# A change to a kernel

A Trainium2 kernel in raw Bass. Each change is traced through the code before it is run; then its result is given, and at the end why.

## The inputs

From the reference program:

~~~python
kernel_name = 'mk_seq_postln_d1_jaxref_r8_00c926'
~~~

The reference program's inputs, by name, type and shape:

~~~text
L0_attn_src: float32 [4, 1024, 128]
L0_attn_ln1_g: float32 [128]
L0_attn_ln1_b: float32 [128]
L0_attn_ln2_g: float32 [128]
L0_attn_ln2_b: float32 [128]
L0_attn_W1: float32 [128, 512]
L0_attn_b1: float32 [512]
L0_attn_W2: float32 [512, 128]
L0_attn_b2: float32 [128]
L0_ffn_w_q: float32 [128, 2048]
L0_ffn_bn_gamma: float32 [2048]
L0_ffn_bn_beta: float32 [2048]
L0_ffn_keys: float32 [8, 32, 2, 128]
L0_ffn_down_embed: float32 [1024, 128]
L0_ffn_up_embed: float32 [1024, 128]
~~~

## The kernel

This version passes the check below. Parts that the changes do not touch are left out, as marked.

~~~python
from contextlib import ExitStack
import concourse.bass as bass
from concourse import mybir
ALU = mybir.AluOpType
ACT = mybir.ActivationFunctionType
AX_X = mybir.AxisListType.X
F32 = mybir.dt.float32
BF16 = mybir.dt.bfloat16
F16 = mybir.dt.float16
P = 128
HEADS = 16
DH = 8
W = 32
WIN = 3 * W
GROUPS = 4
BLOCKS = P // W
VW = DH + 1
FF = 512
FC = FF // P
PK_HEADS = 8
KEYS = 32
TOPK = 8
EXPERTS = KEYS * KEYS
EC = EXPERTS // P
PH = 2 * PK_HEADS
EPS = 1e-5
TERMS = 4
CANDS = 28
GROUP = KEYS // 4
QB = 3
Q_SPLIT = (slice(0, 3 * QB), slice(3 * QB, PH))
MASKED = -1e30
SLACK = 2.0 ** -21
TABLES = "natural_log_exp_and_others"
def attention_and_product_keys(nc, x, x_wrapped, ln1_g, ln1_b, ln2_g, ln2_b, w1, b1, w2, b2, w_q, w_qT,
                               gamma, beta, keysT, downT, up, out):
    tokens = x.shape[0]
    NT = tokens // P
    NQ = NT // 4
    TB = 8
    PAIRS = NT // 2
    with ExitStack() as ctx:
        def sb(name, shape, dt=F32):
            return ctx.enter_context(nc.sbuf_tensor(name, shape, dt))
        def sem(name):
            return ctx.enter_context(nc.semaphore(name))
        def two(name, shape, dt=F32):
            return [sb(f"{name}{p}", shape, dt) for p in range(2)]
        def two_sems(name):
            return [sem(f"{name}{p}") for p in range(2)]
        ps = ctx.enter_context(nc.psum_tensor("ps", [P, 8, 512], F32))
        ident = sb("ident", [P, P])
        ident_bf = sb("ident_bf", [P, P], BF16)
        ones = sb("ones", [P, P])
        zeros = sb("zeros", [P, P + 1], BF16)
        minus_half = sb("minus_half", [P, 16])
        fold4 = sb("fold4", [P, W])
        spread4 = sb("spread4", [W, P])
        quadrant = sb("quadrant", [P, 4])
        head16 = sb("head16", [P, HEADS])
        head_in_group = sb("head_in_group", [P, 4])
        band = sb("band", [W, WIN])
        mask = sb("mask", [P, TB * BLOCKS * WIN], BF16)
        ln1_g_all = sb("ln1_g_all", [P, P])
        ln1_b_all = sb("ln1_b_all", [P, P])
        ln2_g_all = sb("ln2_g_all", [P, P])
# ... lines 67 to 71 left out
        wq_sb = sb("wq_sb", [P, PH * P])
        wqT_sb = sb("wqT_sb", [P, PH, P])
# ... lines 74 to 77 left out
        up_sb = sb("up_sb", [P, EC, P])
        xT = sb("xT", [P, W + tokens + W])
        kept = sb("kept", [P, tokens])
        own_x = two("own_x", [P, P])
        early = sb("early", [P, 4 * EXPERTS])
        windows = [early[:, p * EXPERTS:p * EXPERTS + GROUPS * (P + 2 * W)].rearrange("p (g j) -> p g j", g=GROUPS)
                   for p in range(2)]
        queries = [early[:, 2 * EXPERTS + p * FF:2 * EXPERTS + (p + 1) * FF].rearrange("p (b h i) -> p b h i", b=BLOCKS, h=4)
                   for p in range(2)]
        v_raw = two("v_raw", [WIN, BLOCKS, P])
        v_ones = two("v_ones", [WIN, BLOCKS, HEADS, VW])
        x_tile = two("x_tile", [P, P])
        row_max = two("row_max", [P, GROUPS * BLOCKS])
        SCORES = GROUPS * BLOCKS * WIN
        arena = sb("arena", [P, 4 * SCORES + GROUPS * BLOCKS * P])
# ... lines 93 to 95 left out
            "p (b i) -> p b i", b=BLOCKS) for g in range(GROUPS)]
        rdenom = two("rdenom", [P, 8])
        heads_out = two("heads_out", [P, GROUPS, BLOCKS, DH])
        x_all = arena[:, 0:tokens].rearrange("p (n a d) -> p n a d", a=4, d=P)
        x4 = two("x4", [P, 4, P])
        r1_x1 = sb("r1_x1", [P, 4, 4, P])
        r1 = [r1_x1[:, q] for q in range(2)]
        x1 = [r1_x1[:, 2 + q] for q in range(2)]
        x1_b2 = two("x1_b2", [P, 4, P])
        x_lnb = two("x_lnb", [P, 4, P])
        x1T = sb("x1T", [P, 4 * P])
        hidT = sb("hidT", [P, FC, 4 * P])
        r2 = sb("r2", [P, 4, P])
        y2 = sb("y2", [P, 4, P])
        x3 = two("x3", [P, 4, P + 1])
        stats = sb("stats", [P, 12, 6])
        moments = sb("moments", [P, 12, 2])
        var_eps = sb("var_eps", [P, 12])
        rstd = sb("rstd", [P, 12])
        second_moment = sb("second_moment", [P, P + 1])
        prod = sb("prod", [P, PH, P])
        q_mean = sb("q_mean", [P, PH])
        q_mean2 = sb("q_mean2", [P, PH])
        q_var = sb("q_var", [P, PH])
# ... lines 120 to 129 left out
        top_rel = sb("top_rel", [P, PH, TOPK])
# ... lines 131 to 133 left out
        best_exp = two("best_exp", [P, PK_HEADS, TOPK])
        z = sb("z", [P, PK_HEADS])
        rz = two("rz", [P, PK_HEADS])
        limits = two("limits", [P, PK_HEADS, 8])
        rel_exp = two("rel_exp", [P, PH, KEYS])
        def halves(flat):
            return [flat[:, p * EXPERTS:(p + 1) * EXPERTS] for p in range(2)]
        left = [v.rearrange("p (i h l) -> p i h l", i=KEYS, h=PK_HEADS) for v in halves(wqT_sb[:].rearrange("p a d -> p (a d)"))]
# ... lines 142 to 146 left out
                     for p in range(2)]
        blocks_flat = [arena[:, p * 4 * EXPERTS:(p + 1) * 4 * EXPERTS].rearrange("p (q x) -> p q x", q=4) for p in range(2)]
        act = [early[:, p * EXPERTS:(p + 1) * EXPERTS] for p in range(2)]
        gated = halves(prod[:].rearrange("p a d -> p (a d)"))
        out_tile = two("out_tile", [P, P])
        stats4 = sb("stats4", [P, 6])
        mom4 = sb("mom4", [P, 2])
# ... lines 154 to 158 left out
        consts_ready = sem("consts_ready")
        band_ready = sem("band_ready")
        band_spread = sem("band_spread")
        mask_ready = sem("mask_ready")
        x4_in = two_sems("x4_in")
        x_all_in = [sem(f"x_all_in{n}") for n in range(NQ)]
        a_transposed = sem("a_transposed")
        a_copied = sem("a_copied")
        v_in = two_sems("v_in")
        x_in = two_sems("x_in")
        operands_ready = sem("operands_ready")
        windows_ready = sem("windows_ready")
        v_ready = sem("v_ready")
        scores_done = sem("scores_done")
        max_done = sem("max_done")
# ... lines 174 to 181 left out
        r1_done = sem("r1_done")
# ... lines 183 to 232 left out
        edges_done = sem("edges_done")
# ... lines 234 to 250 left out
        N_WEIGHTS = 15
        block = ctx.enter_context(nc.Block())
        def need(eng, s, n):
            if not isinstance(n, int) or n > 0:
                eng.wait_ge(s, n)
        def hold(eng):
            eng.sem_inc(seq, 1)
        def over_pairs(eng, n, body):
            body(0, True, False)
            with eng.Fori(1, n - 1) as i:
                body(i, False, False)
            body(n - 1, False, True)
        def bcast(ap, dim, n):
            wide = ap.unsqueeze(dim)
            return wide.broadcast_to([n if d == dim else size for d, size in enumerate(wide.shape)])
        def stretch(ap, n):
            return ap.broadcast_to(list(ap.shape[:-1]) + [n])
        def have(t):
            return not isinstance(t, int) or 0 <= t < NT
        def over_tiles(eng, body):
# ... lines 271 to 274 left out
            for i in (PAIRS - 2, PAIRS - 1, PAIRS):
                body(i)
        def tok(t, n=P):
            return bass.ds(t * P, n)
        @block.sync
        def _(sp):
            for n in range(NQ):
                sp.dma_start(x_all[:, n], x[n * 512:(n + 1) * 512, :].rearrange("(a p) d -> p a d", p=P)
                             ).then_inc(x_all_in[n], 16)
            def load_weights():
                row = lambda v: v.rearrange("(a d) -> a d", a=1).broadcast_to([P, P])
                for dst, src in (
                    (ln1_g_all[:], row(ln1_g)), (ln1_b_all[:], row(ln1_b)), (ln2_g_all[:], row(ln2_g)),
                    (ln2_b_all[:], row(ln2_b)), (b2_all[:], row(b2)),
                    (b1_col[:], b1), (w1_sb[:], w1), (w2_sb[:], w2.rearrange("(c p) d -> p c d", p=P)),
                    (wq_sb[:], w_q), (wqT_sb[:], w_qT), (keysT_sb[:], keysT), (gamma_sb[:], gamma), (beta_sb[:], beta),
                    (downT_sb[:], downT), (up_sb[:], up),
                ):
                    sp.dma_start(dst, src).then_inc(weights_in, 16)
            def b1_loads(i, first, last):
                for p in range(2):
                    t = 2 * i + p
                    need(sp, v_ready, t - 1)
                    for b in range(BLOCKS):
                        sp.dma_start(v_raw[p][:, b, :], x_wrapped[bass.ds(t * P + b * W, WIN), :]).then_inc(v_in[p], 16)
                    need(sp, r1_done, t - 1)
                    sp.dma_start(x_tile[p][:], x[tok(t), :]).then_inc(x_in[p], 16)
                if first:
                    load_weights()
            over_pairs(sp, PAIRS, b1_loads)
            def b2_loads(i, first, last):
                for q in range(2):
                    n = 2 * i + q
                    need(sp, xlnb_ready, n - 1)
                    sp.dma_start(x4[q][:], x[bass.ds(n * 512, 512), :].rearrange("(a p) d -> p a d", p=P)
                                 ).then_inc(x4_in[q], 16)
# ... lines 311 to 344 left out
        def _(pool):
            nc.gpsimd.memset(minus_half[:], -0.5)
            nc.gpsimd.memset(ones[:], 1.0)
            nc.gpsimd.memset(zeros[:], 0.0)
            nc.gpsimd.memset(xT[:, 0:W], 0.0)
            nc.gpsimd.memset(xT[:, W + tokens:W + tokens + W], 0.0)
            for q in range(2):
                nc.gpsimd.memset(v_ones[q][:], 1.0)
                nc.gpsimd.memset(x3[q][:], 1.0)
# ... lines 354 to 359 left out
            nc.gpsimd.affine_select(out=band[:], in_=band[:], compare_op=ALU.is_ge, fill=MASKED, base=0,
                                    pattern=[[1, WIN]], channel_multiplier=-1).then_inc(band_ready, 1)
            pool.wait_ge(band_ready, 1)
            nc.gpsimd.affine_select(out=band[:], in_=band[:], compare_op=ALU.is_ge, fill=MASKED, base=2 * W,
                                    pattern=[[-1, WIN]], channel_multiplier=1).then_inc(band_ready, 1)
            pool.wait_ge(consts_ready, 6)
            pool.wait_ge(a_copied, NQ)
            def b1_operands(i, first, last):
                for p in range(2):
                    t = 2 * i + p
                    need(pool, scores_done, GROUPS * (t - 1))
                    hold(pool)
                    nc.gpsimd.tensor_copy(own_x[p][:], xT[:, bass.ds(t * P + W, P)]).then_inc(operands_ready, 1)
                    pool.wait_ge(operands_ready, 5 * t + 1)
                    hold(pool)
                    own = own_x[p][:].rearrange("p (b j) -> p b j", b=BLOCKS)
                    for h in range(4):
                        nc.gpsimd.tensor_scalar(queries[p][:, :, h, :], own, head_in_group[:, h:h + 1], 1.0,
                                                ALU.mult, ALU.mult).then_inc(operands_ready, 1)
                    need(pool, v_in[p], 16 * BLOCKS * (i + 1))
                    need(pool, pv_done, GROUPS * (t - 1))
                    hold(pool)
                    nc.gpsimd.tensor_copy(v_ones[p][:, :, :, 0:DH].rearrange("p b h d -> p (b h) d"),
                                          v_raw[p][:].rearrange("p b (h d) -> p (b h) d", d=DH)).then_inc(v_ready, 1)
            over_pairs(pool, PAIRS, b1_operands)
            pool.wait_ge(weights_in, 16 * N_WEIGHTS)
# ... lines 386 to 422 left out
            def tops(t, p):
# ... lines 424 to 430 left out
                xs, ys = top_rel[:, 0:PK_HEADS, :], top_rel[:, PK_HEADS:PH, :]
                nc.gpsimd.tensor_copy(limits[p][:, :, 2:5:2].rearrange("p h a -> p a h"),
                                      top_rel[:, :, 1].rearrange("p (a h) -> p a h", a=2))
                nc.gpsimd.tensor_tensor(cand[:, :, 0:16].rearrange("p h (a b) -> p h a b", a=2),
                                        bcast(xs[:, :, 0:2], 3, TOPK), bcast(ys, 2, 2), ALU.add)
                nc.gpsimd.tensor_tensor(cand[:, :, 16:CANDS].rearrange("p h (a b) -> p h a b", b=2),
                                        bcast(xs[:, :, 2:TOPK], 3, 2), bcast(ys[:, :, 0:2], 2, TOPK - 2), ALU.add
                                        ).then_inc(cand_ready, 1)
            def thresholds(t, p):
# ... lines 440 to 443 left out
                                        ).then_inc(theta_done, 1)
                pool.wait_ge(theta_done, t + 1)
                hold(pool)
                nc.gpsimd.tensor_tensor(limits[p][:, :, 5:8:2], stretch(theta, 2), limits[p][:, :, 2:5:2], ALU.subtract
                                        ).then_inc(limits_done, 1)
            def scale_right(t, p):
                pool.wait_ge(rz_done, t + 1)
                pool.wait_ge(relexp_done, t + 1)
                hold(pool)
                ey = rel_exp[p][:, PK_HEADS:PH, :]
                nc.gpsimd.tensor_tensor(ey, ey, bcast(rz[p][:], 2, KEYS), ALU.mult).then_inc(scaled, 1)
                pool.wait_ge(scaled, t + 1)
                pool.wait_ge(masked, 2 * t + 1)
                hold(pool)
                nc.gpsimd.tensor_tensor(right[p], right[p], bcast(ey.rearrange("p h j -> p j h"), 3, TERMS), ALU.mult
                                        ).then_inc(right_ready, 1)
# ... lines 460 to 493 left out
        @block.tensor
        def _(pe):
            pe.wait_ge(ident_ready, 2)
            def a_transpose(n):
                pe.wait_ge(x_all_in[n], 16)
                need(pe, a_copied, n - 1)
                for a in range(4):
                    mm = nc.tensor.transpose(ps[:, n % 2, a * P:(a + 1) * P], x_all[:, n, a, :], ident[:])
                mm.then_inc(a_transposed, 1)
            for n in range(NQ // 2):
                a_transpose(n)
            pe.wait_ge(consts_ready, 6)
            pe.wait_ge(band_ready, 2)
            nc.tensor.matmul(ps[:, 2, 0:WIN], spread4[:], band[:], start=True, stop=True).then_inc(band_spread, 1)
            for n in range(NQ // 2, NQ):
                a_transpose(n)
            pe.wait_ge(mask_ready, 3)
            def scores(t, p, half, mask_at):
                groups = (2 * half, 2 * half + 1)
                if half == 0:
                    pe.wait_ge(operands_ready, 5 * (t + 1))
                    pe.wait_ge(windows_ready, t + 1)
                    if isinstance(t, int) and t == 0:
                        pe.wait_ge(a_copied, NQ)
                need(pe, shift_done, 2 * (t - 1) + half + 1)
                for g in groups:
                    nc.tensor.matmul(ps[:, g, 0:BLOCKS * WIN], ident_bf[:], mask[:, mask_at], start=True, stop=False,
                                     skip_group_check=True)
                for b in range(BLOCKS):
                    for g in groups:
                        for h in range(4):
                            mm = nc.tensor.matmul(ps[32 * h:32 * h + 32, g, b * WIN:(b + 1) * WIN], queries[p][:, b, h],
                                                  windows[p][:, g, b * W:b * W + WIN], start=False, stop=True,
                                                  skip_group_check=True)
                        if b == BLOCKS - 1:
                            mm.then_inc(scores_done, 1)
            def probs_transpose(t, p, half):
                pe.wait_ge(exp_done, 2 * t + half + 1)
                if half == 0:
                    need(pe, r1_done, t - 1)
                for g in (2 * half, 2 * half + 1):
                    need(pe, pt_copied, GROUPS * t + g - 1)
                    for b in range(BLOCKS):
                        mm = nc.tensor.transpose(ps[0:WIN, 4 + g % 2, b * P:(b + 1) * P],
                                                 probs[p][:, g * BLOCKS + b, :], ident[:])
                    mm.then_inc(pt_done, 1)
            def values(t, p, half):
                if half == 0:
                    pe.wait_ge(v_ready, t + 1)
                need(pe, norm_done, 2 * (t - 1) + half + 1)
                for g in (2 * half, 2 * half + 1):
                    pe.wait_ge(pt_copied, GROUPS * t + g + 1)
                    for b in range(BLOCKS):
                        k = (g % 2) * BLOCKS + b
                        for h in range(4):
                            mm = nc.tensor.matmul(ps[32 * h:32 * h + 32, 6 + half, k * VW:(k + 1) * VW],
                                                  probsT[g][:, b, 32 * h:32 * h + 32], v_ones[p][:, b, 4 * g + h, :],
                                                  start=True, stop=True)
                    mm.then_inc(pv_done, 1)
            def attn_out(t, p, copied):
                pe.wait_ge(norm_done, 2 * t + 2)
                pe.wait_ge(pt_copied, copied)
                for h in range(4):
                    for b in range(BLOCKS):
                        place = ps[32 * b:32 * b + 32, 4, 0:P].rearrange("p (g h d) -> p h g d", g=GROUPS, h=4)
                        mm = nc.tensor.matmul(place[:, h], ident[:, 32 * h:32 * h + 32], heads_out[p][:, :, b, :],
                                              start=True, stop=True)
                mm.then_inc(attn_done, 1)
            def mask_of(r):
                return bass.ds(r * BLOCKS * WIN, BLOCKS * WIN)
            def b1_tile(t, p, r_next, first, last):
                more = not (last and p == 1)
                probs_transpose(t, p, 0)
                if more:
                    scores(t + 1, 1 - p, 0, mask_of(r_next))
                probs_transpose(t, p, 1)
                values(t, p, 0)
                if not (first and p == 0):
                    attn_out(t - 1, 1 - p, GROUPS * t + 3)
                if more:
                    scores(t + 1, 1 - p, 1, mask_of(r_next))
                values(t, p, 1)
            for half in range(2):
                scores(0, 0, half, mask_of(0))
            BP = TB // 2
            for p in range(2):
                b1_tile(p, p, p + 1, True, False)
            with pe.Fori(1, BP) as j:
                b1_tile(2 * j, 0, 2 * j + 1, False, False)
                b1_tile(2 * j + 1, 1, (2 * j + 2) % TB, False, False)
            with pe.Fori(1, NT // TB - 1) as s:
                with pe.Fori(0, BP) as j:
                    b1_tile(s * TB + 2 * j, 0, 2 * j + 1, False, False)
                    b1_tile(s * TB + 2 * j + 1, 1, (2 * j + 2) % TB, False, False)
            with pe.Fori(0, BP - 1) as j:
                b1_tile(NT - TB + 2 * j, 0, 2 * j + 1, False, False)
                b1_tile(NT - TB + 2 * j + 1, 1, 2 * j + 2, False, False)
            for p in range(2):
                b1_tile(NT - 2 + p, p, TB - 1, False, True)
            def feed_forward(n, q):
                pe.wait_ge(x1_done, n + 1)
                need(pe, x1T_copied, n)
                for a in range(4):
                    mm = nc.tensor.transpose(ps[:, 0, a * P:(a + 1) * P], x1[q][:, a, :], ident[:])
                mm.then_inc(x1T_done, 1)
                pe.wait_ge(x1T_copied, n + 1)
                for c in range(FC):
                    need(pe, relu_done, FC * n + c - 1)
                    nc.tensor.matmul(ps[:, 1 + c % 2, :], w1_sb[:, c * P:(c + 1) * P], x1T[:], start=True, stop=True
                                     ).then_inc(ff1_done, 1)
                pe.wait_ge(relu_done, FC * (n + 1))
                need(pe, r2_done, n)
                for a in range(4):
                    for c in range(FC):
                        mm = nc.tensor.matmul(ps[:, 3, a * P:(a + 1) * P], hidT[:, c, a * P:(a + 1) * P],
                                              w2_sb[:, c, :], start=(c == 0), stop=(c == FC - 1))
                mm.then_inc(ff2_done, 1)
# ... lines 611 to 707 left out
        def _(a):
            def copy(out_ap, in_ap):
                return nc.scalar.activation(out_ap, in_ap, ACT.Copy)
            def a_copy(i, first, last):
                for q in range(2):
                    n = 2 * i + q
                    a.wait_ge(a_transposed, n + 1)
                    copy(xT[:, bass.ds(W + n * 512, 512)], ps[:, q, :]).then_inc(a_copied, 1)
            over_pairs(a, NQ // 2, a_copy)
            def exps(t, p):
                for half in range(2):
                    a.wait_ge(shift_done, 2 * t + half + 1)
                    need(a, pt_done, GROUPS * (t - 2) + 2 * half + 2)
                    s = slice(8 * half, 8 * half + 8)
                    nc.scalar.activation(probs[p][:, s, :], shifted[p][:, s, :], ACT.Exp).then_inc(exp_done, 1)
# ... lines 723 to 809 left out
        def _(v):
            V = nc.vector
            v.wait_ge(ident_ready, 2)
            V.tensor_reduce(fold4[:], ident[:].rearrange("p (q c) -> p c q", q=4), AX_X, ALU.add).then_inc(consts_ready, 1)
            V.tensor_reduce(quadrant[:], ident[:].rearrange("p (q c) -> p q c", q=4), AX_X, ALU.add
                            ).then_inc(consts_ready, 1)
            V.tensor_reduce(head16[:], ident[:].rearrange("p (h e) -> p h e", e=DH), AX_X, ALU.add
                            ).then_inc(consts_ready, 1)
            V.tensor_copy(spread4[:].rearrange("p (q c) -> p q c", q=4), bcast(ident[0:W, 0:W], 1, 4)
                          ).then_inc(consts_ready, 1)
            V.tensor_copy(ident_bf[:], ident[:]).then_inc(consts_ready, 1)
            v.wait_ge(consts_ready, 5)
            V.tensor_copy(row_heads[:], stretch(fold4[:, 0:1], P))
            V.tensor_reduce(head_in_group[:], head16[:].rearrange("p (q h) -> p h q", q=4), AX_X, ALU.add
                            ).then_inc(consts_ready, 1)
            v.wait_ge(band_spread, 1)
            m = mask[:].rearrange("p (b c) -> p b c", c=WIN)
            V.tensor_copy(m, bcast(ps[:, 2, 0:WIN], 1, TB * BLOCKS)).then_inc(mask_ready, 1)
            v.wait_ge(mask_ready, 1)
            V.memset(m[:, 0, 0:W], MASKED).then_inc(mask_ready, 1)
            V.memset(m[:, TB * BLOCKS - 1, 2 * W:WIN], MASKED).then_inc(mask_ready, 1)
            def shift(t, p, half):
                at = 8 * half
                sc = ps[:, 2 * half:2 * half + 2, 0:BLOCKS * WIN].rearrange("p a (b c) -> p a b c", c=WIN)
                mx = row_max[p][:, at:at + 8]
                v.wait_ge(scores_done, GROUPS * t + 2 * half + 2)
                V.tensor_reduce(mx.rearrange("p (a b) -> p a b", a=2), sc, AX_X, ALU.max).then_inc(max_done, 1)
                v.wait_ge(max_done, 2 * t + half + 1)
                need(v, exp_done, 2 * (t - 2) + half + 1)
                V.tensor_tensor(shifted[p][:, at:at + 8, :].rearrange("p (a b) c -> p a b c", a=2), sc,
                                bcast(mx.rearrange("p (a b) -> p a b", a=2), 3, WIN), ALU.subtract
                                ).then_inc(shift_done, 1)
            def normalise(t, p, half):
                pv = ps[:, 6 + half, 0:8 * VW].rearrange("p (k c) -> p k c", c=VW)
                n = 2 * t + half
                v.wait_ge(pv_done, GROUPS * t + 2 * half + 2)
                V.reciprocal(rdenom[half][:], pv[:, :, DH]).then_inc(norm_step, 1)
                v.wait_ge(norm_step, n + 1)
                if half == 0:
                    need(v, attn_done, t - 1)
                V.tensor_tensor(heads_out[p][:, 2 * half:2 * half + 2].rearrange("p g b d -> p (g b) d"), pv[:, :, 0:DH],
                                bcast(rdenom[half][:], 2, DH), ALU.mult).then_inc(norm_done, 1)
            def residual(t, i, p):
                v.wait_ge(attn_done, t + 1)
                v.wait_ge(x_in[p], 16 * (i + 1))
                V.tensor_tensor(kept[:, tok(t)], ps[:, 4, 0:P], x_tile[p][:], ALU.add).then_inc(r1_done, 1)
            def group_windows(t, p):
                need(v, scores_done, GROUPS * (t - 1))
                V.tensor_tensor(windows[p], bcast(xT[:, tok(t, P + 2 * W)], 1, GROUPS),
                                bcast(quadrant[:], 2, P + 2 * W), ALU.mult).then_inc(windows_ready, 1)
            v.wait_ge(a_copied, NQ)
            group_windows(0, 0)
            group_windows(1, 1)
            shift(0, 0, 0)
            shift(0, 0, 1)
            def ln_stats(norm, src):
                for a in range(4):
                    last = V.bn_stats(stats[:, 4 * norm + a, :], src[:, a, :])
                return last
# ... lines 869 to 915 left out
            def b1_dve(i, first, last):
# ... lines 917 to 921 left out
                for p in range(2):
                    t = 2 * i + p
                    if not (last and p == 1):
                        shift(t + 1, 1 - p, 0)
                    if not last:
                        group_windows(t + 2, p)
                    normalise(t, p, 0)
                    if not (first and p == 0):
                        residual(t - 1, i if p == 1 else i - 1, 1 - p)
                    if not (last and p == 1):
                        shift(t + 1, 1 - p, 1)
                    normalise(t, p, 1)
                    if last and p == 0:
                        v.wait_ge(rstd_done, 1)
# ... lines 936 to 1037 left out
                last.then_inc(best_done, 1)
            def edges(t, p):
                v.wait_ge(limits_done, t + 1)
                V.tensor_tensor(limits[p][:, :, 0:2], limits[p][:, :, 6:8], stretch(limits[p][:, :, 2:3], 2), ALU.min
                                ).then_inc(edges_done, 1)
            def normaliser(t, p):
                v.wait_ge(bestexp_done, t + 1)
                V.tensor_reduce(z[:], best_exp[p][:], AX_X, ALU.add).then_inc(z_done, 1)
                v.wait_ge(z_done, t + 1)
                need(v, scaled, t - 1)
                V.reciprocal(rz[p][:], z[:]).then_inc(rz_done, 1)
# ... lines 1049 to 1104 left out
_OUT = ((4, 1024, 128), "float32")
def kernel(**inputs):
# ... lines 1107 to 1111 left out
    arrays = {
        "x": x,
        "x_wrapped": np.concatenate([x[-W:], x, x[:W]]),
        "ln1_g": a["L0_attn_ln1_g"], "ln1_b": a["L0_attn_ln1_b"],
        "ln2_g": a["L0_attn_ln2_g"], "ln2_b": a["L0_attn_ln2_b"],
        "w1": a["L0_attn_W1"], "b1": a["L0_attn_b1"].reshape(FC, P).T,
        "w2": a["L0_attn_W2"], "b2": a["L0_attn_b2"],
# ... lines 1119 to 1126 left out
    args = [nc.dram_tensor(k, v.shape, mybir.dt.from_np(v.dtype), kind="ExternalInput").ap() for k, v in arrays.items()]
    out = nc.dram_tensor("out", (4096, 128), F32, kind="ExternalOutput").ap()
# ... lines 1129 to 1132 left out
~~~

## The check

Each version is built for the chip and then run in the instruction-level simulator with its race detector on. The run must end, and the outputs must be finite and agree with the reference within bounds. A version can fail by a data race, a semaphore race, a deadlock, NaN or inf, wrong values, a read of memory that it has not written, or a refusal by the build. The simulator fills memory that was never written with NaN and refuses most reads of bytes that still belong to an earlier tile.

## Change 1, to the kernel above

~~~diff
--- before.py
+++ after.py
@@ -32,13 +32,19 @@
 MASKED = -1e30
 SLACK = 2.0 ** -21
 TABLES = "natural_log_exp_and_others"
-def attention_and_product_keys(nc, x, x_wrapped, ln1_g, ln1_b, ln2_g, ln2_b, w1, b1, w2, b2, w_q, w_qT,
+def attention_and_product_keys(nc, x, x_wrapped, xT_wrapped, ln1_g, ln1_b, ln2_g, ln2_b, w1, b1, w2, b2, w_q, w_qT,
                                gamma, beta, keysT, downT, up, out):
     tokens = x.shape[0]
     NT = tokens // P
     NQ = NT // 4
-    TB = 8
     PAIRS = NT // 2
+    T = xT_wrapped.shape[1]
+    ROWS = 9 * DH
+    KEY_COLS = 2 * P + 2 * W
+    PART = HEADS * KEY_COLS
+    CHUNKS = ((0, 1), (1, 4), (4, 8), (8, 12), (12, 16))
+    COLS = [slice(2 * P * lo, 2 * P * (hi - 1) + KEY_COLS) for lo, hi in CHUNKS]
+    WIDTH = [cols.stop - cols.start for cols in COLS]
     with ExitStack() as ctx:
         def sb(name, shape, dt=F32):
             return ctx.enter_context(nc.sbuf_tensor(name, shape, dt))
@@ -49,6 +55,7 @@
         def two_sems(name):
             return [sem(f"{name}{p}") for p in range(2)]
         ps = ctx.enter_context(nc.psum_tensor("ps", [P, 8, 512], F32))
+        terms = nc.dram_tensor("terms", (PAIRS, 5 * DH, PART), BF16, kind="Internal").ap()
         ident = sb("ident", [P, P])
         ident_bf = sb("ident_bf", [P, P], BF16)
         ones = sb("ones", [P, P])
@@ -56,11 +63,8 @@
         minus_half = sb("minus_half", [P, 16])
         fold4 = sb("fold4", [P, W])
         spread4 = sb("spread4", [W, P])
-        quadrant = sb("quadrant", [P, 4])
-        head16 = sb("head16", [P, HEADS])
-        head_in_group = sb("head_in_group", [P, 4])
         band = sb("band", [W, WIN])
-        mask = sb("mask", [P, TB * BLOCKS * WIN], BF16)
+        mask = sb("mask", [P, 3 * BLOCKS * WIN], BF16)
         ln1_g_all = sb("ln1_g_all", [P, P])
         ln1_b_all = sb("ln1_b_all", [P, P])
         ln2_g_all = sb("ln2_g_all", [P, P])
@@ -78,12 +82,12 @@
         up_sb = sb("up_sb", [P, EC, P])
         xT = sb("xT", [P, W + tokens + W])
         kept = sb("kept", [P, tokens])
-        own_x = two("own_x", [P, P])
         early = sb("early", [P, 4 * EXPERTS])
-        windows = [early[:, p * EXPERTS:p * EXPERTS + GROUPS * (P + 2 * W)].rearrange("p (g j) -> p g j", g=GROUPS)
-                   for p in range(2)]
-        queries = [early[:, 2 * EXPERTS + p * FF:2 * EXPERTS + (p + 1) * FF].rearrange("p (b h i) -> p b h i", b=BLOCKS, h=4)
-                   for p in range(2)]
+        prod_flat = sb("prod", [P, PART // 2])
+        hid_flat = sb("hid", [P, PART // 2])
+        q_flat, k_flat = ([flat[:, 0:PART // 2].bitcast(BF16)[0:ROWS] for flat in flats]
+                          for flats in ((early, hid_flat), (xT, prod_flat)))
+        q_rows, k_rows = ([flat.rearrange("p (h t) -> p h t", h=HEADS) for flat in flats] for flats in (q_flat, k_flat))
         v_raw = two("v_raw", [WIN, BLOCKS, P])
         v_ones = two("v_ones", [WIN, BLOCKS, HEADS, VW])
         x_tile = two("x_tile", [P, P])
@@ -96,24 +100,28 @@
             "p (b i) -> p b i", b=BLOCKS) for g in range(GROUPS)]
         rdenom = two("rdenom", [P, 8])
         heads_out = two("heads_out", [P, GROUPS, BLOCKS, DH])
-        x_all = arena[:, 0:tokens].rearrange("p (n a d) -> p n a d", a=4, d=P)
         x4 = two("x4", [P, 4, P])
         r1_x1 = sb("r1_x1", [P, 4, 4, P])
         r1 = [r1_x1[:, q] for q in range(2)]
         x1 = [r1_x1[:, 2 + q] for q in range(2)]
         x1_b2 = two("x1_b2", [P, 4, P])
         x_lnb = two("x_lnb", [P, 4, P])
-        x1T = sb("x1T", [P, 4 * P])
-        hidT = sb("hidT", [P, FC, 4 * P])
+        hidT = hid_flat[:, 0:2048].rearrange("p (c i) -> p c i", c=FC)
+        x1T = hid_flat[:, 2048:2560]
         r2 = sb("r2", [P, 4, P])
         y2 = sb("y2", [P, 4, P])
         x3 = two("x3", [P, 4, P + 1])
+        last_terms = sb("last_terms", [P, 3 * WIDTH[4] // 2])
+        x_f32 = [hid_flat[:, 0:WIDTH[0]]] + [kept[:, sum(WIDTH[1:c]):sum(WIDTH[1:c + 1])] for c in range(1, 5)]
+        x_terms = [flat.bitcast(BF16)[:, 0:3 * n].rearrange("p (a t) -> p a t", a=3) for flat, n in zip(
+            (hid_flat[:, 512:1024], r1_x1[:].rearrange("p a b c -> p (a b c)"), wq_sb[:],
+             wqT_sb[:].rearrange("p a d -> p (a d)"), last_terms[:]), WIDTH)]
         stats = sb("stats", [P, 12, 6])
         moments = sb("moments", [P, 12, 2])
         var_eps = sb("var_eps", [P, 12])
         rstd = sb("rstd", [P, 12])
         second_moment = sb("second_moment", [P, P + 1])
-        prod = sb("prod", [P, PH, P])
+        prod = prod_flat[:, 0:PH * P].rearrange("p (a d) -> p a d", a=PH)
         q_mean = sb("q_mean", [P, PH])
         q_mean2 = sb("q_mean2", [P, PH])
         q_var = sb("q_var", [P, PH])
@@ -134,7 +142,7 @@
         best_exp = two("best_exp", [P, PK_HEADS, TOPK])
         z = sb("z", [P, PK_HEADS])
         rz = two("rz", [P, PK_HEADS])
-        limits = two("limits", [P, PK_HEADS, 8])
+        limits = two("limits", [P, PK_HEADS, 10])
         rel_exp = two("rel_exp", [P, PH, KEYS])
         def halves(flat):
             return [flat[:, p * EXPERTS:(p + 1) * EXPERTS] for p in range(2)]
@@ -147,7 +155,7 @@
                      for p in range(2)]
         blocks_flat = [arena[:, p * 4 * EXPERTS:(p + 1) * 4 * EXPERTS].rearrange("p (q x) -> p q x", q=4) for p in range(2)]
         act = [early[:, p * EXPERTS:(p + 1) * EXPERTS] for p in range(2)]
-        gated = halves(prod[:].rearrange("p a d -> p (a d)"))
+        gated = halves(prod_flat[:])
         out_tile = two("out_tile", [P, P])
         stats4 = sb("stats4", [P, 6])
         mom4 = sb("mom4", [P, 2])
@@ -161,13 +169,16 @@
         band_spread = sem("band_spread")
         mask_ready = sem("mask_ready")
         x4_in = two_sems("x4_in")
-        x_all_in = [sem(f"x_all_in{n}") for n in range(NQ)]
-        a_transposed = sem("a_transposed")
-        a_copied = sem("a_copied")
+        x_f32_in = [sem(f"x_f32_in{c}") for c in range(5)]
+        x_high = sem("x_high")
+        x_rest = sem("x_rest")
+        x_mid = sem("x_mid")
+        x_split = sem("x_split")
+        terms_out = [sem(f"terms_out{c}") for c in range(5)]
+        first_rows_in = two_sems("first_rows_in")
+        rows_in = two_sems("rows_in")
         v_in = two_sems("v_in")
         x_in = two_sems("x_in")
-        operands_ready = sem("operands_ready")
-        windows_ready = sem("windows_ready")
         v_ready = sem("v_ready")
         scores_done = sem("scores_done")
         max_done = sem("max_done")
@@ -278,9 +289,8 @@
             return bass.ds(t * P, n)
         @block.sync
         def _(sp):
-            for n in range(NQ):
-                sp.dma_start(x_all[:, n], x[n * 512:(n + 1) * 512, :].rearrange("(a p) d -> p a d", p=P)
-                             ).then_inc(x_all_in[n], 16)
+            for c in range(5):
+                sp.dma_start(x_f32[c], xT_wrapped[:, COLS[c]]).then_inc(x_f32_in[c], 16)
             def load_weights():
                 row = lambda v: v.rearrange("(a d) -> a d", a=1).broadcast_to([P, P])
                 for dst, src in (
@@ -291,17 +301,58 @@
                     (downT_sb[:], downT), (up_sb[:], up),
                 ):
                     sp.dma_start(dst, src).then_inc(weights_in, 16)
-            def b1_loads(i, first, last):
-                for p in range(2):
-                    t = 2 * i + p
-                    need(sp, v_ready, t - 1)
-                    for b in range(BLOCKS):
-                        sp.dma_start(v_raw[p][:, b, :], x_wrapped[bass.ds(t * P + b * W, WIN), :]).then_inc(v_in[p], 16)
-                    need(sp, r1_done, t - 1)
-                    sp.dma_start(x_tile[p][:], x[tok(t), :]).then_inc(x_in[p], 16)
+            def keep_terms(c):
+                sp.wait_ge(x_split, c + 1)
+                for i in range(*CHUNKS[c]):
+                    src = x_terms[c][:, :, 2 * P * (i - CHUNKS[c][0]):2 * P * (i - CHUNKS[c][0]) + KEY_COLS]
+                    for at, n in ((0, 3), (3, 2)):
+                        dst = terms[i, DH * at:DH * (at + n)].rearrange("(a c) (h t) -> (c h) a t", a=n, t=KEY_COLS)
+                        sp.dma_start(dst, src[:, 0:n]).then_inc(terms_out[c], 16)
+            def rows(i, u, landed, heads=slice(0, HEADS)):
+                part = slice(heads.start * KEY_COLS, heads.stop * KEY_COLS)
+                at = terms[bass.ds(i, 1), 0:1, part]
+                for dst, step in ((q_flat[u], 0), (k_flat[u], DH * PART)):
+                    sp.dma_start(dst[:, part], bass.AP(at.tensor, at.offset, [[PART, 3 * DH], [step, 3],
+                                                                              [1, part.stop - part.start]])
+                                 ).then_inc(landed, 16)
+            def v_load(t, p):
+                need(sp, v_ready, t - 1)
+                at = x_wrapped[bass.ds(t * P, WIN), :]
+                sp.dma_start(v_raw[p][:], bass.AP(at.tensor, at.offset, [[P, WIN], [W * P, BLOCKS], [1, P]])
+                             ).then_inc(v_in[p], 16)
+            def x_load(t, p):
+                need(sp, r1_done, t - 1)
+                sp.dma_start(x_tile[p][:], x[tok(t), :]).then_inc(x_in[p], 16)
+            def b1_loads(j, first, last):
                 if first:
+                    for p in range(2):
+                        v_load(p, p)
+                        x_load(p, p)
+                    keep_terms(0)
+                    sp.wait_ge(terms_out[0], 32)
+                    for half in range(2):
+                        rows(0, 0, first_rows_in[half], slice(8 * half, 8 * half + 8))
+                    keep_terms(1)
+                    sp.wait_ge(terms_out[1], 96)
+                    rows(1, 1, rows_in[1])
+                    for p in range(2):
+                        v_load(2 + p, p)
+                    for c in range(2, 5):
+                        keep_terms(c)
+                    for c in range(2, 5):
+                        sp.wait_ge(terms_out[c], 128)
                     load_weights()
-            over_pairs(sp, PAIRS, b1_loads)
+                    for p in range(2):
+                        x_load(2 + p, p)
+                    return
+                for u in range(2):
+                    i = 2 * j + u
+                    sp.wait_ge(scores_done, 2 * GROUPS * (i - 1))
+                    rows(i, u, rows_in[u])
+                    for p in range(2):
+                        v_load(2 * i + p, p)
+                        x_load(2 * i + p, p)
+            over_pairs(sp, NQ, b1_loads)
             def b2_loads(i, first, last):
                 for q in range(2):
                     n = 2 * i + q
@@ -346,8 +397,6 @@
             nc.gpsimd.memset(minus_half[:], -0.5)
             nc.gpsimd.memset(ones[:], 1.0)
             nc.gpsimd.memset(zeros[:], 0.0)
-            nc.gpsimd.memset(xT[:, 0:W], 0.0)
-            nc.gpsimd.memset(xT[:, W + tokens:W + tokens + W], 0.0)
             for q in range(2):
                 nc.gpsimd.memset(v_ones[q][:], 1.0)
                 nc.gpsimd.memset(x3[q][:], 1.0)
@@ -362,21 +411,10 @@
             pool.wait_ge(band_ready, 1)
             nc.gpsimd.affine_select(out=band[:], in_=band[:], compare_op=ALU.is_ge, fill=MASKED, base=2 * W,
                                     pattern=[[-1, WIN]], channel_multiplier=1).then_inc(band_ready, 1)
-            pool.wait_ge(consts_ready, 6)
-            pool.wait_ge(a_copied, NQ)
             def b1_operands(i, first, last):
                 for p in range(2):
                     t = 2 * i + p
-                    need(pool, scores_done, GROUPS * (t - 1))
-                    hold(pool)
-                    nc.gpsimd.tensor_copy(own_x[p][:], xT[:, bass.ds(t * P + W, P)]).then_inc(operands_ready, 1)
-                    pool.wait_ge(operands_ready, 5 * t + 1)
-                    hold(pool)
-                    own = own_x[p][:].rearrange("p (b j) -> p b j", b=BLOCKS)
-                    for h in range(4):
-                        nc.gpsimd.tensor_scalar(queries[p][:, :, h, :], own, head_in_group[:, h:h + 1], 1.0,
-                                                ALU.mult, ALU.mult).then_inc(operands_ready, 1)
-                    need(pool, v_in[p], 16 * BLOCKS * (i + 1))
+                    pool.wait_ge(v_in[p], 16 * (i + 1))
                     need(pool, pv_done, GROUPS * (t - 1))
                     hold(pool)
                     nc.gpsimd.tensor_copy(v_ones[p][:, :, :, 0:DH].rearrange("p b h d -> p (b h) d"),
@@ -431,6 +469,7 @@
                 xs, ys = top_rel[:, 0:PK_HEADS, :], top_rel[:, PK_HEADS:PH, :]
                 nc.gpsimd.tensor_copy(limits[p][:, :, 2:5:2].rearrange("p h a -> p a h"),
                                       top_rel[:, :, 1].rearrange("p (a h) -> p a h", a=2))
+                nc.gpsimd.tensor_copy(limits[p][:, :, 7:10:2], stretch(top_rel[:, 0:PK_HEADS, 1:2], 2))
                 nc.gpsimd.tensor_tensor(cand[:, :, 0:16].rearrange("p h (a b) -> p h a b", a=2),
                                         bcast(xs[:, :, 0:2], 3, TOPK), bcast(ys, 2, 2), ALU.add)
                 nc.gpsimd.tensor_tensor(cand[:, :, 16:CANDS].rearrange("p h (a b) -> p h a b", b=2),
@@ -444,7 +483,7 @@
                                         ).then_inc(theta_done, 1)
                 pool.wait_ge(theta_done, t + 1)
                 hold(pool)
-                nc.gpsimd.tensor_tensor(limits[p][:, :, 5:8:2], stretch(theta, 2), limits[p][:, :, 2:5:2], ALU.subtract
+                nc.gpsimd.tensor_tensor(limits[p][:, :, 5:9:3], stretch(theta, 2), limits[p][:, :, 2:5:2], ALU.subtract
                                         ).then_inc(limits_done, 1)
             def scale_right(t, p):
                 pool.wait_ge(rz_done, t + 1)
@@ -494,39 +533,33 @@
         @block.tensor
         def _(pe):
             pe.wait_ge(ident_ready, 2)
-            def a_transpose(n):
-                pe.wait_ge(x_all_in[n], 16)
-                need(pe, a_copied, n - 1)
-                for a in range(4):
-                    mm = nc.tensor.transpose(ps[:, n % 2, a * P:(a + 1) * P], x_all[:, n, a, :], ident[:])
-                mm.then_inc(a_transposed, 1)
-            for n in range(NQ // 2):
-                a_transpose(n)
-            pe.wait_ge(consts_ready, 6)
+            pe.wait_ge(consts_ready, 3)
             pe.wait_ge(band_ready, 2)
             nc.tensor.matmul(ps[:, 2, 0:WIN], spread4[:], band[:], start=True, stop=True).then_inc(band_spread, 1)
-            for n in range(NQ // 2, NQ):
-                a_transpose(n)
             pe.wait_ge(mask_ready, 3)
-            def scores(t, p, half, mask_at):
+            def scores(t, j, k, half):
                 groups = (2 * half, 2 * half + 1)
-                if half == 0:
-                    pe.wait_ge(operands_ready, 5 * (t + 1))
-                    pe.wait_ge(windows_ready, t + 1)
-                    if isinstance(t, int) and t == 0:
-                        pe.wait_ge(a_copied, NQ)
+                p, u = k % 2, k // 2
+                kind = j % 2 if k == 0 else 1 + j % 2 if k == 3 else 1
+                mask_at = bass.ds(kind * (BLOCKS * WIN), BLOCKS * WIN)
+                if isinstance(t, int) and t == 0:
+                    pe.wait_ge(first_rows_in[half], 32)
+                elif half == 0:
+                    need(pe, rows_in[u], 32 * (j + u))
                 need(pe, shift_done, 2 * (t - 1) + half + 1)
-                for g in groups:
-                    nc.tensor.matmul(ps[:, g, 0:BLOCKS * WIN], ident_bf[:], mask[:, mask_at], start=True, stop=False,
-                                     skip_group_check=True)
                 for b in range(BLOCKS):
                     for g in groups:
                         for h in range(4):
-                            mm = nc.tensor.matmul(ps[32 * h:32 * h + 32, g, b * WIN:(b + 1) * WIN], queries[p][:, b, h],
-                                                  windows[p][:, g, b * W:b * W + WIN], start=False, stop=True,
+                            mm = nc.tensor.matmul(ps[32 * h:32 * h + 32, g, b * WIN:(b + 1) * WIN],
+                                                  q_rows[u][:, 4 * g + h, p * P + (b + 1) * W:p * P + (b + 2) * W],
+                                                  k_rows[u][:, 4 * g + h, p * P + b * W:p * P + b * W + WIN],
+                                                  start=b == 0, stop=False,
                                                   skip_group_check=True)
-                        if b == BLOCKS - 1:
-                            mm.then_inc(scores_done, 1)
+                def edges_of(columns):
+                    return columns.rearrange("p (b s c) -> p b s c", s=3, c=W)[:, :, 0:3:2]
+                for g in groups:
+                    nc.tensor.matmul(edges_of(ps[:, g, 0:BLOCKS * WIN]), ident_bf[:], edges_of(mask[:, mask_at]),
+                                     start=False, stop=True, skip_group_check=True).then_inc(scores_done, 1)
             def probs_transpose(t, p, half):
                 pe.wait_ge(exp_done, 2 * t + half + 1)
                 if half == 0:
@@ -559,37 +592,24 @@
                         mm = nc.tensor.matmul(place[:, h], ident[:, 32 * h:32 * h + 32], heads_out[p][:, :, b, :],
                                               start=True, stop=True)
                 mm.then_inc(attn_done, 1)
-            def mask_of(r):
-                return bass.ds(r * BLOCKS * WIN, BLOCKS * WIN)
-            def b1_tile(t, p, r_next, first, last):
-                more = not (last and p == 1)
-                probs_transpose(t, p, 0)
-                if more:
-                    scores(t + 1, 1 - p, 0, mask_of(r_next))
-                probs_transpose(t, p, 1)
-                values(t, p, 0)
-                if not (first and p == 0):
-                    attn_out(t - 1, 1 - p, GROUPS * t + 3)
-                if more:
-                    scores(t + 1, 1 - p, 1, mask_of(r_next))
-                values(t, p, 1)
+            def b1_pe(j, first, last):
+                for k in range(4):
+                    t, p = 4 * j + k, k % 2
+                    following = (t + 1, j + k // 3, (k + 1) % 4)
+                    more = not (last and k == 3)
+                    if more:
+                        scores(*following, 0)
+                    probs_transpose(t, p, 0)
+                    if more:
+                        scores(*following, 1)
+                    probs_transpose(t, p, 1)
+                    values(t, p, 0)
+                    if not (first and k == 0):
+                        attn_out(t - 1, 1 - p, GROUPS * t + 3)
+                    values(t, p, 1)
             for half in range(2):
-                scores(0, 0, half, mask_of(0))
-            BP = TB // 2
-            for p in range(2):
-                b1_tile(p, p, p + 1, True, False)
-            with pe.Fori(1, BP) as j:
-                b1_tile(2 * j, 0, 2 * j + 1, False, False)
-                b1_tile(2 * j + 1, 1, (2 * j + 2) % TB, False, False)
-            with pe.Fori(1, NT // TB - 1) as s:
-                with pe.Fori(0, BP) as j:
-                    b1_tile(s * TB + 2 * j, 0, 2 * j + 1, False, False)
-                    b1_tile(s * TB + 2 * j + 1, 1, (2 * j + 2) % TB, False, False)
-            with pe.Fori(0, BP - 1) as j:
-                b1_tile(NT - TB + 2 * j, 0, 2 * j + 1, False, False)
-                b1_tile(NT - TB + 2 * j + 1, 1, 2 * j + 2, False, False)
-            for p in range(2):
-                b1_tile(NT - 2 + p, p, TB - 1, False, True)
+                scores(0, 0, 0, half)
+            over_pairs(pe, NQ, b1_pe)
             def feed_forward(n, q):
                 pe.wait_ge(x1_done, n + 1)
                 need(pe, x1T_copied, n)
@@ -708,12 +728,11 @@
         def _(a):
             def copy(out_ap, in_ap):
                 return nc.scalar.activation(out_ap, in_ap, ACT.Copy)
-            def a_copy(i, first, last):
-                for q in range(2):
-                    n = 2 * i + q
-                    a.wait_ge(a_transposed, n + 1)
-                    copy(xT[:, bass.ds(W + n * 512, 512)], ps[:, q, :]).then_inc(a_copied, 1)
-            over_pairs(a, NQ // 2, a_copy)
+            for c in range(5):
+                a.wait_ge(x_f32_in[c], 16)
+                copy(x_terms[c][:, 0], x_f32[c]).then_inc(x_high, 1)
+                a.wait_ge(x_rest, c + 1)
+                copy(x_terms[c][:, 1], x_f32[c]).then_inc(x_mid, 1)
             def exps(t, p):
                 for half in range(2):
                     a.wait_ge(shift_done, 2 * t + half + 1)
@@ -811,23 +830,23 @@
             V = nc.vector
             v.wait_ge(ident_ready, 2)
             V.tensor_reduce(fold4[:], ident[:].rearrange("p (q c) -> p c q", q=4), AX_X, ALU.add).then_inc(consts_ready, 1)
-            V.tensor_reduce(quadrant[:], ident[:].rearrange("p (q c) -> p q c", q=4), AX_X, ALU.add
-                            ).then_inc(consts_ready, 1)
-            V.tensor_reduce(head16[:], ident[:].rearrange("p (h e) -> p h e", e=DH), AX_X, ALU.add
-                            ).then_inc(consts_ready, 1)
             V.tensor_copy(spread4[:].rearrange("p (q c) -> p q c", q=4), bcast(ident[0:W, 0:W], 1, 4)
                           ).then_inc(consts_ready, 1)
             V.tensor_copy(ident_bf[:], ident[:]).then_inc(consts_ready, 1)
-            v.wait_ge(consts_ready, 5)
+            v.wait_ge(consts_ready, 3)
             V.tensor_copy(row_heads[:], stretch(fold4[:, 0:1], P))
-            V.tensor_reduce(head_in_group[:], head16[:].rearrange("p (q h) -> p h q", q=4), AX_X, ALU.add
-                            ).then_inc(consts_ready, 1)
+            def split_x(c):
+                v.wait_ge(x_high, c + 1)
+                V.tensor_tensor(x_f32[c], x_f32[c], x_terms[c][:, 0], ALU.subtract).then_inc(x_rest, 1)
+                v.wait_ge(x_mid, c + 1)
+                V.tensor_tensor(x_terms[c][:, 2], x_f32[c], x_terms[c][:, 1], ALU.subtract).then_inc(x_split, 1)
+            split_x(0)
             v.wait_ge(band_spread, 1)
             m = mask[:].rearrange("p (b c) -> p b c", c=WIN)
-            V.tensor_copy(m, bcast(ps[:, 2, 0:WIN], 1, TB * BLOCKS)).then_inc(mask_ready, 1)
+            V.tensor_copy(m, bcast(ps[:, 2, 0:WIN], 1, 3 * BLOCKS)).then_inc(mask_ready, 1)
             v.wait_ge(mask_ready, 1)
             V.memset(m[:, 0, 0:W], MASKED).then_inc(mask_ready, 1)
-            V.memset(m[:, TB * BLOCKS - 1, 2 * W:WIN], MASKED).then_inc(mask_ready, 1)
+            V.memset(m[:, 3 * BLOCKS - 1, 2 * W:WIN], MASKED).then_inc(mask_ready, 1)
             def shift(t, p, half):
                 at = 8 * half
                 sc = ps[:, 2 * half:2 * half + 2, 0:BLOCKS * WIN].rearrange("p a (b c) -> p a b c", c=WIN)
@@ -853,13 +872,8 @@
                 v.wait_ge(attn_done, t + 1)
                 v.wait_ge(x_in[p], 16 * (i + 1))
                 V.tensor_tensor(kept[:, tok(t)], ps[:, 4, 0:P], x_tile[p][:], ALU.add).then_inc(r1_done, 1)
-            def group_windows(t, p):
-                need(v, scores_done, GROUPS * (t - 1))
-                V.tensor_tensor(windows[p], bcast(xT[:, tok(t, P + 2 * W)], 1, GROUPS),
-                                bcast(quadrant[:], 2, P + 2 * W), ALU.mult).then_inc(windows_ready, 1)
-            v.wait_ge(a_copied, NQ)
-            group_windows(0, 0)
-            group_windows(1, 1)
+            for c in range(1, 5):
+                split_x(c)
             shift(0, 0, 0)
             shift(0, 0, 1)
             def ln_stats(norm, src):
@@ -923,13 +937,10 @@
                     t = 2 * i + p
                     if not (last and p == 1):
                         shift(t + 1, 1 - p, 0)
-                    if not last:
-                        group_windows(t + 2, p)
-                    normalise(t, p, 0)
+                        shift(t + 1, 1 - p, 1)
                     if not (first and p == 0):
                         residual(t - 1, i if p == 1 else i - 1, 1 - p)
-                    if not (last and p == 1):
-                        shift(t + 1, 1 - p, 1)
+                    normalise(t, p, 0)
                     normalise(t, p, 1)
                     if last and p == 0:
                         v.wait_ge(rstd_done, 1)
@@ -1038,8 +1049,8 @@
                 last.then_inc(best_done, 1)
             def edges(t, p):
                 v.wait_ge(limits_done, t + 1)
-                V.tensor_tensor(limits[p][:, :, 0:2], limits[p][:, :, 6:8], stretch(limits[p][:, :, 2:3], 2), ALU.min
-                                ).then_inc(edges_done, 1)
+                V.tensor_reduce(limits[p][:, :, 0:2], limits[p][:, :, 6:10].rearrange("p h (a e) -> p h a e", e=2), AX_X,
+                                ALU.min).then_inc(edges_done, 1)
             def normaliser(t, p):
                 v.wait_ge(bestexp_done, t + 1)
                 V.tensor_reduce(z[:], best_exp[p][:], AX_X, ALU.add).then_inc(z_done, 1)
@@ -1112,6 +1123,7 @@
     arrays = {
         "x": x,
         "x_wrapped": np.concatenate([x[-W:], x, x[:W]]),
+        "xT_wrapped": np.concatenate([x[-W:], x, x[:W]]).reshape(-1, HEADS, DH).transpose(2, 1, 0).reshape(P, -1),
         "ln1_g": a["L0_attn_ln1_g"], "ln1_b": a["L0_attn_ln1_b"],
         "ln2_g": a["L0_attn_ln2_g"], "ln2_b": a["L0_attn_ln2_b"],
         "w1": a["L0_attn_W1"], "b1": a["L0_attn_b1"].reshape(FC, P).T,
~~~

### Trace

1. Hunks in order.
 - Signature: `xT_wrapped` added; constants ROWS=72, KEY_COLS=320, PART=5120, CHUNKS, COLS, WIDTH.
 - DRAM `terms` (16, 40, 5120) bf16.
 - `quadrant`, `head16`, `head_in_group` and `own_x` go; `mask` shrinks to 3 tiles.
 - `early`, `hid_flat`, `xT`, `prod_flat` carry q and k rows in bf16; `x_f32` and `x_terms` alias hid, kept, r1_x1, wq_sb, wqT_sb, last_terms.
 - `limits` grows from 8 to 10 columns; `gated` comes from `prod_flat`.
 - Semaphores: x_f32_in, x_high, x_rest, x_mid, x_split, terms_out, first_rows_in and rows_in replace x_all_in, a_*, operands_ready and windows_ready.
 - SP: loads, `keep_terms`, `rows`, `v_load`, `x_load`, loop over NQ.
 - Pool: xT memsets and query building removed; `limits` copies changed.
 - PE: transposes removed, `scores` rewritten, `b1_pe` replaces `b1_tile`.
 - ACT: split copies. DVE: `split_x`, mask width, b1 order, `edges`. Host: `xT_wrapped`.

2. Sizes. NT=32, PAIRS=16, NQ=8. COLS are 0..320, 256..1088, 1024..2112, 2048..3136, 3072..4160, so WIDTH is 320, 832, 1088, 1088, 1088, ending at the 4160 wrapped tokens. The kept slices end at 832+3*1088=4096, the width of kept. Three bf16 terms need 960 of 1024, 2496 of 4096, 3264 of 4096 (twice), and 3264 of 2*1632. Rows need 2560 fp32 words: early has 4096, xT 4160, hid and prod 2560. Every view fits.

3. Is the host layout matched by the store? `transpose(2, 1, 0).reshape(P, -1)` puts channel c, head h on partition 16c+h. The destination `"(a c) (h t) -> (c h) a t"` merges c (step 5120) with h (step 320); 16*320=5120, so the merge is one uniform step and the same order. Rows 0-23 hold high, mid, low; rows 24-39 high, mid.

4. Are all products formed? `rows` reads `[[PART, 24], [step, 3], [1, n]]`: row (r,s) of q is term row r, of k row r+8s, at most 39. So term a meets terms a, a+1, a+2 modulo 3: nine products, contracted on 72 partitions. The source is 24×3×n against a destination of 72×n, equal in element count and in order. The source repeats elements, which the Trainium skill allows for a DMA source. How the builder matches those two shapes, or carries `at.offset` with a dynamic index, is not visible.

5. Split arithmetic. ACT writes high, DVE waits `x_high` c+1 and subtracts into `x_f32`, increments x_rest; ACT waits it and writes mid, increments x_mid; DVE waits it and writes low, increments x_split. The in-place write happens after ACT has read for high. Every cross-engine read has a semaphore attached to its producer. Three bf16 parts carry about fp32 precision.

6. Do the aliased bytes get overwritten too soon? Chunk 0 lies in hid columns 0..320 and 512..1024; `rows(1, 1, ...)` writes hid only after `terms_out[0]` ≥32 (one pair, two DMAs). wq_sb and wqT_sb are written by `load_weights()` only after terms_out 2, 3, 4 reach 128 = 4*2*16. terms_out[1] is 3*2*16=96. kept is written by `residual` on DVE after its wait for attn_done, which PE raises only after norm_done, a DVE increment behind all five splits; their second half already waited for ACT's last read. The pair loads from DRAM also follow these waits. No gap here.

7. Row semaphores. First pair: `first_rows_in[half]`, two DMAs, 32 each; half 0 covers heads 0-7, which are groups 0 and 1. rows_in[0] starts with pair 2, so tile 4 (j=1, u=0) waits 32 and pair 2j waits 32j. rows_in[1] starts with pair 1, wait 32(j+1). Tile 1 waits on 0, which is skipped, but PE already waited for both halves at tile 0. Reuse: `scores_done` ≥ 8(i-1) covers pairs up to i-2, the previous owner of slot u; each scores call increments twice per half, 4 per tile. At i=15: 112 = tiles 0..27. It closes. The next increment cannot come before the earlier rows_in wait was met, since scores_done follows that wait.

8. Does SP wait in a cycle? First body: v_load(2), v_load(3) need v_ready 1 and 2, which Pool gives without pv_done. x_load(2) needs residual(0), from PE tile 1, whose leading scores(2) uses rows(1), already issued. x_load(3) needs residual(1), from tile 2, whose scores(3) uses the same rows. j=1: rows(2) needs tiles 0, 1. x_load(4) needs residual(2) in tile 3, whose scores(4) needs rows(2), issued. x_load(5) needs residual(3), tile 4, needing v_load(4), issued. rows(3) follows, before tile 5's scores(6). The last trip, j=7, has the same pattern; PE skips scores at k=3. There are stalls but no cycle.

9. PE and DVE order. PE tile t: scores(t+1) half 0, transpose half 0, scores half 1, transpose half 1, values 0, attn_out(t-1), values 1. scores(t+1) wants `shift_done` of tile t, issued in DVE trip t-1. DVE does both shifts, `residual(t-1)`, then both normalises; residual needs attn_out(t-1), which needs norm_done 2t and values(t,0), never normalise of t. The moved residual therefore closes. b1_act and probs_copy are left out.
 Startup: ACT chunk 1 waits for DVE, which waits for band_spread and the mask; PE needs consts_ready 3 (three increments remain) and band_ready 2. This moves.

10. PSUM. For each bank g and quadrant h, b=0 has start=True, clearing that bank × quadrant by the Trainium skill's zero region. b=1..3 find clear bits and overwrite. The mask matmul adds at the outer 32-column blocks, whose bits are set in all quadrants. Does the skipped middle need the mask? The band allows r ≤ c ≤ r+64; for c in 32..63 and r in 0..31 both hold, so no. The middle never receives stop=True, but `skip_group_check=True` stands and the skill says `last_mm` has no effect.

11. Mask kind: t%8=0 means j even, k=0, kind 0 (left masked); t%8=7 means j odd, k=3, kind 2; otherwise 1. For the look-ahead out of k=3 the tuple passes j+1, k=0. Query columns p*128+32(b+1) skip the wrapped 32; the last key column is 128+96+96=320. Heads 4g+h match `v_ones`.

12. v loads: `[[P, WIN], [W * P, BLOCKS], [1, P]]` gives row t*128+r+32b, last 3968+95+96=4159. It is one DMA per tile, and Pool waits 16(i+1). Pool's removed wait on consts_ready served the queries, which are gone.

13. limits: columns 2, 4 hold x1, y1; 7 and 9 hold x1; `5:9:3` writes 5 and 8 as theta-x1, theta-y1. `edges` reduces (6,7) and (8,9): min(col 6, x1), min(theta-y1, x1), which is the former pair. Column 6's writer is unseen, as are classes and masks, which may read other columns. Pool writes the new copy beside the old one, and edges follows limits_done.

14. Space grows by 6528+2048+128, less 3840, 1024 and about 96: about 3.7 KB per partition. The total cannot be formed from the printed lines; those printed come well under 208 KiB.

15. Weighing. Nothing certain to fail was found. What stays open is the hand-built `bass.AP` with dynamic offset, the 24×3 against 72 shape, and unseen readers of limits. The riskiest new access is the reuse of `q_flat`/`k_flat`, closed by `sp.wait_ge(scores_done, 2 * GROUPS * (i - 1))`. The forecast is a pass.

Verdict before the run: it passes the check (chance of passing: 80 in 100).

### Result

The version passed the check. It also gave the right result on a Trainium2 chip.

## Why change 1 passed

A near version failed with a semaphore race:

~~~text
SemaphoreRace: PE (I-1071) waits for semaphore $122 rows_in0 >= 32, which can be met by SP (I-65) (incremented it to 16), SP (I-66) (incremented it to 32) and also by SP (I-67) (incremented it to 48), SP (I-68) (incremented it to 64): on hardware the wait may pass after either.
~~~

From that version to this one:

~~~diff
--- before.py
+++ after.py
@@ -176,4 +176,5 @@
         x_split = sem("x_split")
         terms_out = [sem(f"terms_out{c}") for c in range(5)]
+        first_rows_in = two_sems("first_rows_in")
         rows_in = two_sems("rows_in")
         v_in = two_sems("v_in")
@@ -308,5 +309,5 @@
                         dst = terms[i, DH * at:DH * (at + n)].rearrange("(a c) (h t) -> (c h) a t", a=n, t=KEY_COLS)
                         sp.dma_start(dst, src[:, 0:n]).then_inc(terms_out[c], 16)
-            def rows(i, u, heads=slice(0, HEADS)):
+            def rows(i, u, landed, heads=slice(0, HEADS)):
                 part = slice(heads.start * KEY_COLS, heads.stop * KEY_COLS)
                 at = terms[bass.ds(i, 1), 0:1, part]
@@ -314,5 +315,5 @@
                     sp.dma_start(dst[:, part], bass.AP(at.tensor, at.offset, [[PART, 3 * DH], [step, 3],
                                                                               [1, part.stop - part.start]])
-                                 ).then_inc(rows_in[u], 16)
+                                 ).then_inc(landed, 16)
             def v_load(t, p):
                 need(sp, v_ready, t - 1)
@@ -331,8 +332,8 @@
                     sp.wait_ge(terms_out[0], 32)
                     for half in range(2):
-                        rows(0, 0, slice(8 * half, 8 * half + 8))
+                        rows(0, 0, first_rows_in[half], slice(8 * half, 8 * half + 8))
                     keep_terms(1)
                     sp.wait_ge(terms_out[1], 96)
-                    rows(1, 1)
+                    rows(1, 1, rows_in[1])
                     for p in range(2):
                         v_load(2 + p, p)
@@ -348,5 +349,5 @@
                     i = 2 * j + u
                     sp.wait_ge(scores_done, 2 * GROUPS * (i - 1))
-                    rows(i, u)
+                    rows(i, u, rows_in[u])
                     for p in range(2):
                         v_load(2 * i + p, p)
@@ -543,7 +544,7 @@
                 mask_at = bass.ds(kind * (BLOCKS * WIN), BLOCKS * WIN)
                 if isinstance(t, int) and t == 0:
-                    pe.wait_ge(rows_in[0], 32 * (half + 1))
+                    pe.wait_ge(first_rows_in[half], 32)
                 elif half == 0:
-                    pe.wait_ge(rows_in[u], 32 * (j + 2 - u))
+                    need(pe, rows_in[u], 32 * (j + u))
                 need(pe, shift_done, 2 * (t - 1) + half + 1)
                 for b in range(BLOCKS):
~~~

Tile 0's rows are loaded in two head halves by back-to-back `rows(0, 0, first_rows_in[half], ...)` calls, so that PE can start on heads 0 to 7 early. Nothing on SP separates the four DMAs.

The near version counted all four on `rows_in[0]`, and PE waited for `32 * (half + 1)`. The message shows it: `rows_in0 >= 32` can be met by I-65 and I-66, and also by I-67 and I-68, which raise it to 48 and 64. The message names the PE wait. It is half 0 of tile 0: the near version's other waits on `rows_in[0]` ask for 64 or more.

The rule is a skill page's: a DMA's 16 increments come from engines that finish independently, so two DMAs in flight on one semaphore can fill each other's count. Wrong values on the chip from the near version: not run.

Here each half has its own semaphore and `pe.wait_ge(first_rows_in[half], 32)` needs both of its DMAs in full. `rows_in[0]` then starts at pair 2, which `need(pe, rows_in[u], 32 * (j + u))` matches: 32 at j=1. Later increments cannot mix, because `sp.wait_ge(scores_done, 2 * GROUPS * (i - 1))` holds pair i until pair i-2, the slot's last owner, has been scored, hence after PE's wait on it.

The trace in hindsight. The forecast was right. Step 7 decided it: it counted 32 on each `first_rows_in[half]` and 32j and 32(j+1) on `rows_in`, and showed that the next increment follows the earlier wait. Step 15 named the slot reuse as riskiest. The near version broke at the split first pair, which step 7 had also closed.

Step 4 left open the hand-built `bass.AP` with a dynamic offset and 24×3 rows against 72. The build and the right result, on the simulator and on the chip, settle that for this kernel. Step 13's unseen readers of `limits` and step 9's remark on `b1_act` and `probs_copy` rested on left-out lines; step 14's total could not be formed. The result shows that none of them broke this run.

To carry over. When a load is split so that its consumer can start on the first part, check that the parts in flight together do not count on one semaphore, and recompute every later threshold on the semaphore that lost those increments.
